# A change to a kernel

A Trainium2 kernel in raw Bass. Each change is traced through the code before it is run; then its result is given, and at the end why.

## The inputs

From the reference program:

~~~python
kernel_name = 'mk_xattn_ffn_d1_seqx_r8_f5a9f1'
~~~

The reference program's inputs, by name, type and shape:

~~~text
x: float32 [16, 256, 128]
ctx_1024: float32 [16, 64, 128]
L0_xattn_Wk: float32 [128, 128]
L0_xattn_Wv: float32 [128, 128]
L0_xattn_bv: float32 [128]
L0_xattn_Wq: float32 [128, 128]
L0_xattn_bq: float32 [128]
L0_xattn_Wo: float32 [128, 128]
L0_xattn_bo: float32 [128]
L0_ffn_Wr: float32 [128, 8]
L0_ffn_br: float32 [8]
L0_ffn_W1: float32 [8, 128, 512]
L0_ffn_b1: float32 [8, 512]
L0_ffn_g1: float32 [8, 512]
L0_ffn_be1: float32 [8, 512]
L0_ffn_W2: float32 [8, 512, 128]
L0_ffn_b2: float32 [8, 128]
L0_ffn_g2: float32 [8, 128]
L0_ffn_be2: float32 [8, 128]
~~~

## The kernel

This version passes the check below. Parts that the changes do not touch are left out, as marked.

~~~python
import concourse.bass as bass
import numpy as np
from concourse import mybir
from contextlib import ExitStack
F32, F16, BF16, U32, I32 = (mybir.dt.float32, mybir.dt.float16, mybir.dt.bfloat16, mybir.dt.uint32,
                            mybir.dt.int32)
ALU = mybir.AluOpType
ACT = mybir.ActivationFunctionType
AX = mybir.AxisListType
class Count:
    def __init__(self, sem):
        self.sem, self.n = sem, 0
# ... lines 13 to 15 left out
def build(nc, A, out):
    P = 128
    B, S, D = A["x"].shape
    KEYS = A["ctx_1024"].shape[1]
    TOKENS = B * S
    TILES = TOKENS // P
    E, _, F = A["L0_ffn_W1"].shape
    K = 2
# ... lines 24 to 30 left out
    SLOT_TILES = K * TOKENS // P + E - 1
# ... lines 32 to 34 left out
    PACKS = -(-SLOT_TILES // PACK)
# ... lines 36 to 48 left out
    with ctx:
# ... lines 50 to 178 left out
        row_tab = sb("row_tab", [1, SLOT_TILES], U32)
# ... lines 180 to 222 left out
        LAG1, LAG2 = 2, 4
        def sd1(j):
            return sd[(j + LAG1) % 4][:, 0:1]
        def rs1(j):
            return rs[(j + LAG1) % 4][:, 0:1]
        def sd2(j):
            return sd[(j + LAG2) % 4][:, 1:2]
        def rs2(j):
            return rs[(j + LAG2) % 4][:, 1:2]
        def rooted(p):
            return p - LAG1 + 1
# ... lines 234 to 243 left out
        def offset_bank(g):
            if g < 2:
                return psX[g]
            return psH[(SLOT_TILES - 5 + g) % 3] if g < 5 else psY[(SLOT_TILES - 8 + g) % 3]
# ... lines 248 to 313 left out
        p_h, s_rh, s_rl, p_y, s_hsum, s_s2, s_vv, s_std1, s_u, s_ur, s_st2, s_ag2, s_std2, s_w, \
            s_rs, s_z = (signal(n) for n in (
# ... lines 316 to 350 left out
        def sync(eng):
# ... lines 352 to 421 left out
            def answers_back(g):
                done = min(group_done(g), SLOT_TILES)
# ... lines 424 to 429 left out
            for g in range(GROUPS - 2):
                back_at[min(max(max(back_at, default=0) + 3, group_done(g) + NX + 2), SLOT_TILES - 1)] = g
            for j in range(NX, SLOT_TILES):
# ... lines 433 to 453 left out
        def gpsimd(eng):
# ... lines 455 to 533 left out
            def answer(j):
                eng.wait_ge(s_z, j + 1)
                if j + NZ >= SLOT_TILES:
# ... lines 537 to 563 left out
            for p in range(SLOT_TILES + 4):
                if 0 <= p - 4 < SLOT_TILES:
                    answer(p - 4)
                if p + LEAD < SLOT_TILES:
# ... lines 568 to 571 left out
        def tensor(eng):
# ... lines 573 to 883 left out
            def offset_sums(g):
# ... lines 885 to 887 left out
                elif 2 <= g < 5:
                    eng.wait_ge(s_rl, SLOT_TILES - 4 + g)
                elif g >= 5:
                    eng.wait_ge(s_u, SLOT_TILES - 7 + g)
# ... lines 892 to 910 left out
            for p in range(SLOT_TILES):
                down_hi(p)
                if p + 2 < SLOT_TILES:
                    addresses(p + 2)
                down_lo(p)
                if p + 2 < SLOT_TILES:
# ... lines 917 to 924 left out
        def scalar(eng):
# ... lines 926 to 1053 left out
            root1_guess(1)
            key_bias(1)
            for n in range(1, GROUPS + 1):
                if n <= 2:
                    root2_guess(n - 1)
                if n < GROUPS:
                    probs(n)
                if n > 2:
                    root2_guess(n - 1)
                if n == 7:
                    w_up(7)
                    w_down(0)
                if n == 8:
                    w_up_low(1)
                    w_up_low(2)
                if n == 1:
                    keys(1)
                if n in (3, 6):
                    values(n // 3)
                if n == 6:
                    w_rows_copy(1)
                if n < GROUPS - 1:
                    xT_copy(n + 1)
                if 2 < n < GROUPS:
                    pT_copy(n)
                xt_(n - 1)
                if n == 2:
                    pT_copy(2)
                pay_hi(n - 1)
                gate_exp(n - 1)
                if n == 1:
                    pT_copy(1)
                if n < GROUPS:
                    x2_copy(n)
                if n == 1:
                    sd_rows(1)
                if n == 4:
                    w_rows_copy(0)
                if n == 2:
                    eng.wait_ge(ld_w2[0], 16)
                    eng.wait_ge(ld_w2[1], 16)
                for c in DOWN_SQUARES.get(n, ()):
                    square_sum(1, w2_flat, w1h, c)
                if n == min(UP_SQUARES):
                    eng.wait_ge(ld_b1, 16)
                    eng.wait_ge(s_w1x, E)
                for c in UP_SQUARES.get(n, ()):
                    square_sum(0, w1f[:, :], w1l, c)
                if n == min(UP_HI):
                    eng.wait_ge(s_scale, 1)
                    scaled_ident()
                if n == 7:
                    w_up_low(0)
                    c2_scaled()
                for e_ in UP_HI.get(n, ()):
                    w_up(e_)
                for e_ in DOWN_HI.get(n, ()):
                    w_down(e_)
            def share_copy():
                eng.wait_ge(p_share, 1)
                eng.wait_ge(s_zero, 16 * (E + 1))
                copy(partsT, psX[0][0:2 * GT * E, :]).then_inc(s_shareT, 1)
            def relu1(j):
                eng.wait_ge(p_h, j + 1)
                eng.activation(rh_all(j), psH[j % 3][:, :].rearrange("p (c n) -> p c n", c=FC), ACT.Relu
                               ).then_inc(s_rh, 1)
            def sum_(j):
                eng.wait_ge(p_y, j + 1)
                eng.activation(square_mask[j % 2][:, P:P + 1], psY[j % 3][:, D + P:D + P + 1], ACT.Copy, scale=-1.0 / F
                               ).then_inc(s_hsum, 1)
            def std1(j):
                eng.wait_ge(s_s2, j + 1)
                eng.activation(vv[j % 4][:, :], s2[j % 4][:, :], ACT.Relu).then_inc(s_vv, 1)
                eng.wait_ge(s_vv, j + 1)
                eng.activation(sd1(j), vv[j % 4][:, :], ACT.Sqrt, bias=epsS[:, 0:1], scale=1.0 / F
                               ).then_inc(s_std1, 1)
            def relu2(j):
                eng.wait_ge(s_u, j + 1)
                eng.activation(ur[j % 3], u[j % 3], ACT.Relu).then_inc(s_ur, 1)
            def std2(j):
# ... lines 1134 to 1140 stand in the diff
            def scaled(j):
                eng.wait_ge(s_rg, j + 1)
                eng.activation(z[j % NW], w_[j % 3], ACT.Copy, scale=rg[j % 4][:, :]).then_inc(s_z, 1)
            w_down_low(0)
            w_down(4)
            w_down_low(1)
            w_down(5)
            w_down(6)
            w_down(7)
            w_down_low(2)
            w_down_low(3)
            relu1(0)
            relu1(1)
            eng.activation(y1[:, 0:1], ones[:, 0:1], ACT.Sqrt)
            for p in range(SLOT_TILES + LAG2):
                if 0 < p and p + 1 < SLOT_TILES:
                    relu1(p + 1)
                if 0 <= p - 1 < SLOT_TILES:
# ... lines 1159 to 1172 stand in the diff
                eng.wait_ge(s_res, g + 1)
                eng.dma_start(out_v[:, 2 * g:2 * g + 2, :, :], pairs(ya[g][1])).then_inc(s_out, 16)
        @block.vector
        def vector(eng):
            stat, root1, root2, smx, sums, tops, poss, scl, tabs, gat = (Count(q) for q in (
                q_stat, q_root1, q_root2, q_max, q_sum, q_top, q_pos, q_scale, q_tab, q_gate))
            def wkq_centred():
                wkq_ = Count(q_wkq)
                from_pe(eng, "wr_mean")
                eng.scalar_tensor_tensor(out=ident_wr[:, D:], in0=bank[6][:, 256:256 + E], scalar=-1.0 / D, in1=wr[:, :],
                                         op0=ALU.mult, op1=ALU.add).then_inc(c_wrc, 1)
                from_pe(eng, "wkq")
                wkq_.up(eng.bn_stats(wkq_st[:, :], bank[0][:, 0:D]))
                eng.wait_ge(wkq_.sem, wkq_.n)
                wkq_.up(eng.bn_aggr(wkq_mv[:, :], wkq_st[:, :]))
                eng.wait_ge(wkq_.sem, wkq_.n)
                eng.tensor_scalar(wkq[:, :], bank[0][:, 0:D], wkq_mv[:, 0:1], SCALE, ALU.subtract, ALU.mult
                                  ).then_inc(c_wkq, 1)
            def stats1(g):
                eng.wait_ge(ld_x[g], 16)
                for i in range(GT):
                    n = g * GT + i
                    t = eng.bn_stats(st1a[:, n, :], x[:, n, :])
                stat.up(t)
            def newton(k, v, y_, yy, vyy, z, r):
                a = y_ if k < 3 else z
                if k % 3 == 0:
                    return eng.tensor_tensor(yy, a, a, ALU.mult)
                if k % 3 == 1:
                    return eng.scalar_tensor_tensor(out=vyy, in0=yy, scalar=-0.5, in1=v, op0=ALU.mult, op1=ALU.mult)
                return eng.scalar_tensor_tensor(out=z if k == 2 else r, in0=vyy, scalar=1.5, in1=a, op0=ALU.add,
                                                op1=ALU.mult)
            def var1_(n):
                tiles = slice(0, FIRST) if n == 0 else slice(FIRST, TILES)
                eng.wait_ge(q_stat, stat.n)
                eng.tensor_tensor(apart[:, tiles], st1a[:, tiles, 1], st1a[:, tiles, 4], ALU.subtract)
                stat.up(eng.scalar_tensor_tensor(out=within[:, tiles], in0=st1a[:, tiles, 2], scalar=D * EPS,
                                                 in1=st1a[:, tiles, 5], op0=ALU.add, op1=ALU.add))
                eng.wait_ge(q_stat, stat.n)
                stat.up(eng.scalar_tensor_tensor(out=apart2[:, tiles], in0=apart[:, tiles], scalar=0.25,
                                                 in1=apart[:, tiles], op0=ALU.mult, op1=ALU.mult))
                eng.wait_ge(q_stat, stat.n)
                eng.scalar_tensor_tensor(out=ve1[:, tiles], in0=within[:, tiles], scalar=1.0 / D, in1=apart2[:, tiles],
                                         op0=ALU.mult, op1=ALU.add).then_inc(s_var1, 1)
            def root1_(n):
                tiles = slice(0, FIRST) if n == 0 else slice(FIRST, TILES)
                v, y_, yy, vyy, z, r = (t[:, tiles] for t in (ve1, y1, yy1, vyy1, z1, rstd1))
                for k in range(6):
                    if k == 0:
                        eng.wait_ge(s_guess1, n + 1)
                    else:
                        eng.wait_ge(q_root1, root1.n)
                    root1.up(newton(k, v, y_, yy, vyy, z, r))
                eng.wait_ge(q_root1, root1.n)
                eng.tensor_tensor(dev1[:, tiles], v, r, ALU.mult).then_inc(s_sd, 1)
                root1.up(eng.tensor_scalar(nrstd1[:, tiles], r, -1.0, None, ALU.mult))
            def max_(g):
                maxima(g)
                max_scaled(g)
            def maxima(g):
                eng.wait_ge(p_score, g + 1)
                if g >= 1:
                    eng.wait_ge(s_prob, g)
                smx.up(eng.tensor_reduce(smax[:, :], bank[1][:, 0:GT * KEYS].rearrange("p (i k) -> p i k", i=GT),
                                         AX.X, ALU.max))
            def max_scaled(g):
                eng.wait_ge(q_max, smx.n)
                eng.wait_ge(q_root1, 7 if g * GT < FIRST else 14)
                eng.tensor_tensor(nmax[:, :], smax[:, :], nrstd1[:, g * GT:(g + 1) * GT], ALU.mult).then_inc(s_smax, 1)
            def normed(g):
                eng.wait_ge(s_prob, g + 1)
                sums.up(eng.reciprocal(rsum[:, :], psum_[:, :]))
                if g >= 1:
                    eng.wait_ge(p_pT, g)
                eng.wait_ge(q_sum, sums.n)
                eng.tensor_tensor(prob[:, :, :], ex[:, :, :], per_key(rsum[:, :]), ALU.mult).then_inc(s_norm, 1)
            def stats2(g, scores=None):
                if scores is not None:
                    maxima(scores)
                eng.wait_ge(s_x2, g + 1)
# ... lines 1253 to 1408 left out
            def words(n):
                first, last = ((0, WHOLE), (WHOLE, SLOT_TILES))[n]
# ... lines 1411 to 1586 left out
            def affine(j):
                eng.wait_ge(s_rs, rooted(j + LAG1))
# ... lines 1589 to 1596 left out
            def gained(j):
                eng.wait_ge(s_ag2, j + 1)
                if j + LAG2 - 1 >= SLOT_TILES:
# ... lines 1600 to 1602 left out
            def roots(p):
                if p - LAG1 < SLOT_TILES:
                    eng.wait_ge(s_std1, p - LAG1 + 1)
                else:
                    eng.wait_ge(s_std2, p - LAG2 + 1)
                eng.reciprocal(rs[p % 4][:, :], sd[p % 4][:, :]).then_inc(s_rs, 1)
            for p in range(SLOT_TILES + LAG2):
                if p < SLOT_TILES:
# ... lines 1611 to 1617 left out
                if 0 <= p - 2 < SLOT_TILES:
                    columns(p - 2)
                if p >= LAG1:
                    roots(p)
                if 0 <= p - 3 < SLOT_TILES:
                    aggr2(p - 3)
                if 0 <= p - 2 < SLOT_TILES:
                    affine(p - 2)
                if 0 <= p - 1 < SLOT_TILES:
                    square_sums(p - 1)
                if 0 <= p - 3 < SLOT_TILES:
                    gained(p - 3)
                if 0 <= p - 2 < SLOT_TILES:
# ... lines 1631 to 1690 left out
~~~

## The check

Each version is built for the chip and then run in the instruction-level simulator with its race detector on. The run must end, and the outputs must be finite and agree with the reference within bounds. A version can fail by a data race, a semaphore race, a deadlock, NaN or inf, wrong values, a read of memory that it has not written, or a refusal by the build. The simulator fills memory that was never written with NaN and refuses most reads of bytes that still belong to an earlier tile. The race detector takes semaphore waits and drains, with what follows from them, as order. Queue order serves between TensorE's matmuls and transposes, except in the row-tile case below; on another engine it does not order a compute instruction's write after an earlier compute instruction's read, whatever the distance. It also counts as data races, when nothing orders them, two engines on one PSUM bank and 32-partition quadrant, reads included; two matmuls from different row tiles of one tiling mode into one bank and quadrant; and two Pool instructions in which different Q7 cores both read or both write the same 16 partitions, the cores being counted from each operand's start partition. A wait on an engine's compute instruction covers its earlier compute instructions. Most reads of SBUF or PSUM bytes last written under another tensor's name are refused, padding included.

## Change 1, to the kernel above

~~~diff
--- before.py
+++ after.py
@@ -1134,7 +1134,6 @@
                 eng.wait_ge(s_ag2, j + 1)
                 eng.activation(sd2(j), mv2[j % 4][:, 1:2], ACT.Sqrt, bias=epsS[:, 1:2]).then_inc(s_std2, 1)
             def gate_share(j):
-                eng.wait_ge(s_rs, rooted(j + LAG2))
                 eng.wait_ge(s_word[j % NS], 16 * (j // NS + 1))
                 eng.activation(rg[j % 4][:, :], rs2(j), ACT.Copy, scale=words_of[:, j % NW, 1:2].bitcast(F32)
                                ).then_inc(s_rg, 1)
@@ -1159,14 +1158,14 @@
                     sum_(p - 1)
                 if 0 <= p - 3 < SLOT_TILES:
                     std2(p - 3)
-                if 0 <= p - 4 < SLOT_TILES:
-                    gate_share(p - 4)
                 if 0 <= p - 2 < SLOT_TILES:
                     relu2(p - 2)
                 if 0 <= p - 4 < SLOT_TILES:
-                    scaled(p - 4)
+                    gate_share(p - 4)
                 if 0 <= p - 1 < SLOT_TILES:
                     std1(p - 1)
+                if 0 <= p - 4 < SLOT_TILES:
+                    scaled(p - 4)
                 if p == SHARE_AT + 1:
                     share_copy()
             for g in range(GROUPS - 1):
~~~

### Trace

1. Hunk by hunk:
 - Hunk 1: `gate_share(j)` loses `eng.wait_ge(s_rs, rooted(j + LAG2))`. It still waits on `s_word[j % NS]`, reads `rs2(j)` and `words_of`, writes `rg[j % 4]` and increments `s_rg`.
 - Hunk 2: in trip p of the ScalarE loop, `gate_share(p - 4)` moves behind `relu2(p - 2)`, and `scaled(p - 4)` moves behind `std1(p - 1)`. This touches `rg`, `z`, `s_rg`, `s_z`, `ur`, `vv` and `sd`. No shapes change.

2. What the removed wait covered. `rs2(j)` is `rs[(j + 4) % 4][:, 1:2]`. The writer is VectorE: `eng.reciprocal(rs[p % 4][:, :], sd[p % 4][:, :]).then_inc(s_rs, 1)` in `roots(p)`, called for `p >= LAG1`. `roots(2)` makes `s_rs` 1 and `roots(p)` makes it p-1. `rooted(j + 4)` is j+3, which is exactly `roots(j + 4)`. So `gate_share(p - 4)` needs `roots(p)` of the same trip.

3. Does another wait supply this in the first such trip, p=4? ScalarE runs `std2(1)` first, waiting `s_ag2 >= 2`. VectorE's trip 4 runs `columns(2)`, `roots(4)`, `aggr2(1)`. `s_ag2` is named for `aggr2`, whose body is left out; taking it as the increment, value 2 comes after `roots(4)` on that queue, and a wait on an engine's compute instruction covers its earlier compute instructions. A second path is `relu2(2)`, with `s_u >= 3`: `affine(2)` itself waits `s_rs >= rooted(4) = 3`. `gate_share(0)` is behind both.

4. Middle trip, p=10: `std2(7)` waits `s_ag2 >= 8`, from `aggr2(7)` placed after `roots(10)`; `relu2(8)` waits `s_u >= 9`, from `affine(8)`, behind `s_rs >= 9`. `gate_share(6)` reads `rs[2]` column 1, written by `roots(10)`. The steady state is covered, and the move behind `relu2` looks intended for it.

5. Tail, with S = `SLOT_TILES`; the loop runs to p = S+3.
 - p=S+1: `relu2(S-1)` and `std2(S-2)` still run, so it is covered.
 - p=S+2: `relu2(p - 2)` is off, since S is not below S. `std2(S-1)` still waits `s_ag2 >= S`, from `aggr2(S-1)`, behind `roots(S+2)`. `gate_share(S-2)` is covered.
 - p=S+3: `relu1`, `sum_`, `std2(S)`, `relu2(S+1)` and `std1(S+2)` are all off. Only `gate_share(S-1)` and then `scaled(S-1)` remain of the moved chain.

6. Is anything left between `roots(S+3)` and `gate_share(S-1)`? The read is `rs[(S+3) % 4][:, 1:2]`. VectorE's writer takes the else branch, `eng.wait_ge(s_std2, p - LAG2 + 1)`, so `s_std2 >= S`, met by `std2(S-1)` from ScalarE's trip S+2. That orders the write after `std2(S-1)`, not before the read. ScalarE's intervening work is `gate_share(S-2)` and `scaled(S-2)`; the latter waits `s_rg >= S-1`, its own engine's count. Then the only wait is `s_word[(S-1) % NS]`, in multiples of 16, a DMA completion bringing in the slot's word. The DMA's issuing lines are left out, but the printed code shows no link from it to the final reciprocal. `share_copy`, were it to fall this late, waits on `p_share` and `s_zero`; in trip S+3 it would stand behind the read. The Trainium skill's architecture page states that engines run in parallel and synchronize only through semaphores. The read and write are therefore unordered. A read that wins takes column 1 as `roots(S-1)` left it, an older tile's root.

7. Does the reorder deadlock? `relu2(p - 2)` needs `affine(p - 2)`, which needs `roots(p)`, which needs `s_std1 >= p-1`, from `std1(p - 2)` in the previous ScalarE trip. `std1(p - 1)` waits on `s_s2`, whose `square_sums(p - 1)` follows `affine` and has `sum_(p - 1)` already issued. Printed lines show no need of `s_rg` or this trip's `s_z` there. `gained(p - 3)` comes after `square_sums`. No cycle is visible.

8. Reuse of `rg[j % 4]`: `gate_share(j)` overwrites what `scaled(j-4)` read. `scaled(j-3)` waits `s_rg >= j-2`; `gate_share(j-3)` is issued after `scaled(j-4)`, so that wait covers it. For `rs`, `roots(p)` overwrites column 1 read by `gate_share(p-8)` in ScalarE's trip p-4; `s_std1 >= p-1`, from trip p-1, lies beyond that read, as does `s_std2` in the tail. For `sd`, `std2(p - 3)` is behind `aggr2(p - 3)` and hence past `roots(p - 3)`. These close.

9. Weighing: all trips up to S+2 inherit the removed order from `s_ag2`, but the last `gate_share(S-1)` has neither the `std2` nor the `relu2` wait in front of it. The unordered pair exists on every schedule, so the race detector should report it. A stale final-tile scale is the consequence, ranked second. The forecast is a data race on `rs[(S+3) % 4]` between VectorE's last reciprocal and ScalarE's last gate share.

Verdict before the run: it fails with a data race (chance of passing: 5 in 100).

### Result

The version failed with a data race.

~~~text
RaceCondition: Single-core race (core 0)
READ(rs_2) without proper synchronization with prior op WRITE(rs_2) which is DVE instruction #1043, but this READ is only synchronized with DVE instructions through #1041.
Prior Instruction I-12121 : DVE Reciprocal wait:S[std2]>=71 out=[dt.float32@rs_2_set:[[2, 128], [1, 2]]] in=[dt.float32@sd_2_set:[[2, 128], [1, 2]]]  update:S[rstd]++1
Current Instruction I-9534 : ACT Activation wait:S[words6]>=144 out=[dt.float32@rg_2_set:[[1, 128], [1, 1]]] in=[dt.float32@rs_2_set+1:[[2, 128], [1, 1]], 0, dt.float32@words_of_set+1:[[20, 128], [1, 1]], 0] func=ActivationFunctionType.Copy  update:S[gate_over_sd]++1
~~~

## Trying a fix

Step 6 found this. With 71 slot tiles, the `std2>=71` reciprocal is `roots(74)`, writing `rs_2`; the `words6>=144` read is `gate_share(70)`, ordered only through #1041, not #1043. The last share needs `s_rs >= 73`; waiting inside `gate_share`, for that tile alone, keeps the reorder.

~~~diff
--- before.py
+++ after.py
@@ -1135,4 +1135,6 @@
                 eng.activation(sd2(j), mv2[j % 4][:, 1:2], ACT.Sqrt, bias=epsS[:, 1:2]).then_inc(s_std2, 1)
             def gate_share(j):
+                if j + 1 == SLOT_TILES:
+                    eng.wait_ge(s_rs, rooted(j + LAG2))
                 eng.wait_ge(s_word[j % NS], 16 * (j // NS + 1))
                 eng.activation(rg[j % 4][:, :], rs2(j), ACT.Copy, scale=words_of[:, j % NW, 1:2].bitcast(F32)
~~~

The wait orders the last share after `roots(74)`, the 73rd increment of `s_rs`, and so after `gained(70)`, whose output `scaled(70)` reads. It cannot block: `roots(74)` itself waits only for `std2(70)`, issued one ScalarE trip earlier, and the `s_z` wait of `gained(70)` ahead of it is met by `scaled(67)`, earlier still. Shares 0 to 69 have `std2` in front of them, behind their reciprocals. No space changes. The remaining risk is a second race in left-out lines that relied on the removed wait, which looks small. Chance of passing: 91 in 100.

The patched version passed the check.

The run confirms that a wait on `s_rs` at the last share alone is enough under the check; the patched version was not run on a chip. The patch cures the fault and keeps both the reorder and the dropped wait for tiles 0 to 69. That `gained(70)` supplies what `scaled(70)` reads, and that shares 0 to 69 inherit their order through `std2`, rests on left-out bodies.

## Why change 1 failed

The deciding rule comes from the Trainium skill's architecture page: engines run in parallel and synchronize only through semaphores. Before the change, the direct wait in `gate_share` protected the read in every trip, the last included. Without it a chip could use the older value that `roots(70)` left and scale the last tile wrongly (not run).

The trace in hindsight. The forecast was right. Step 6 decided it, after step 5 walked the tail. Steps 3 to 5 rested on the left-out body of `aggr2` for `s_ag2`, step 6 on the unseen DMA behind `s_word`, and step 7 on left-out VectorE bodies. The message settles the `s_word` doubt: that wait brings no order with the final reciprocal. The patched version leaves out the direct wait for j below 70 and passes, which supports the inherited order there, step 5's reading of `gate_share(S-2)` included. The trace did not ask what else the removed wait ordered. It also put `scaled(70)` behind `gained(70)`, which VectorE issues between `aggr2(70)` and `roots(74)`, and without it no printed wait orders that pair. That `gained` writes the `w_` tile which `scaled` reads rests on its left-out body; the added wait restores this order too.

To carry over. When a wait is dropped because neighbouring stages of a software pipeline imply it, check the drain trips, where the guards switch those neighbours off, and find for the last consumer a remaining wait that follows its own producer.
